# Tail of the last attention head: PSUM bank layout, score ring depth and PE issue order in `pe_last`

A Trainium2 kernel in raw Bass, reviewed for correctness before it was run.

## The reference

~~~python
import numpy as np
import jax
import jax.numpy as jnp
def _softmax(x, axis=-1):
    return jax.nn.softmax(x, axis=axis)
def _gelu(x):
    return jax.nn.gelu(x, approximate=True)
def _silu(x):
    return jax.nn.silu(x)
def _sigmoid(x):
    return jax.nn.sigmoid(x)
def _layernorm(x, axis=-1, eps=1e-05):
    m = jnp.mean(x, axis=axis, keepdims=True)
    v = jnp.var(x, axis=axis, keepdims=True)
    return (x - m) / jnp.sqrt(v + eps)
def _scatter_add(tgt, idx, src, axis=0):
    return tgt.at[idx].add(src)
def _segment_sum(src, seg, n):
    return jax.ops.segment_sum(src, seg, n)
kernel_name = 'mk_prb_d1_jaxref_r4_4993da'
def setup_inputs(seed: int=0):
    np.random.seed(seed)
    _w = jnp.asarray
    def _L0_attn_setup():
        import jax, jax.numpy as jnp
        import numpy as np
        EMBED_DIM = 256
        NUM_HEADS = 16
        HEAD_DIM = EMBED_DIM // NUM_HEADS
        LN_EPS = 1e-05
        def _layernorm(x, g, b):
            mu = jnp.mean(x, axis=-1, keepdims=True)
            var = jnp.mean(jnp.square(x - mu), axis=-1, keepdims=True)
            return (x - mu) * jax.lax.rsqrt(var + LN_EPS) * g + b
        key = jax.random.key(seed)
        ks = jax.random.split(key, 5)
        N, L, C = (32, 577, EMBED_DIM)
        x = jax.random.normal(ks[0], (N, L, C), dtype=jnp.float32)
        ln1_g = jnp.ones((C,), dtype=jnp.float32)
        ln1_b = jnp.zeros((C,), dtype=jnp.float32)
        w_in = jax.random.normal(ks[1], (3 * C, C), dtype=jnp.float32) * C ** (-0.5)
        b_in = jax.random.normal(ks[2], (3 * C,), dtype=jnp.float32) * 0.02
        w_out = jax.random.normal(ks[3], (C, C), dtype=jnp.float32) * C ** (-0.5)
        b_out = jax.random.normal(ks[4], (C,), dtype=jnp.float32) * 0.02
        return {'x': x, 'ln1_g': ln1_g, 'ln1_b': ln1_b, 'w_in': w_in, 'b_in': b_in, 'w_out': w_out, 'b_out': b_out}
    _L0_attn_in = _L0_attn_setup()
    def _L0_ffn_setup():
        import jax, jax.numpy as jnp
        import numpy as np
        EMB = 256
        FF = 4 * EMB
        def _ternary(w):
            scale = jnp.maximum(jnp.mean(jnp.abs(w)), 1e-08)
            w_t = jnp.clip(jnp.round(w / scale), -1.0, 1.0)
            return w + jax.lax.stop_gradient(w_t - w)
        key = jax.random.key(seed)
        kx, k1, k2, kb1, kb2 = jax.random.split(key, 5)
        x = jax.random.normal(kx, (4, 512, EMB), dtype=jnp.float32)
        lim1 = 1.0 / np.sqrt(EMB)
        lim2 = 1.0 / np.sqrt(FF)
        W1 = jax.random.uniform(k1, (FF, EMB), jnp.float32, -lim1, lim1)
        b1 = jax.random.uniform(kb1, (FF,), jnp.float32, -lim1, lim1)
        W2 = jax.random.uniform(k2, (EMB, FF), jnp.float32, -lim2, lim2)
        b2 = jax.random.uniform(kb2, (EMB,), jnp.float32, -lim2, lim2)
        return {'x': x, 'W1': W1, 'b1': b1, 'W2': W2, 'b2': b2}
    _L0_ffn_in = _L0_ffn_setup()
    _d = {'L0_attn_x': _L0_attn_in['x'], 'L0_attn_ln1_g': _L0_attn_in['ln1_g'], 'L0_attn_ln1_b': _L0_attn_in['ln1_b'], 'L0_attn_w_in': _L0_attn_in['w_in'], 'L0_attn_b_in': _L0_attn_in['b_in'], 'L0_attn_w_out': _L0_attn_in['w_out'], 'L0_attn_b_out': _L0_attn_in['b_out'], 'L0_ffn_W1': _L0_ffn_in['W1'], 'L0_ffn_b1': _L0_ffn_in['b1'], 'L0_ffn_W2': _L0_ffn_in['W2'], 'L0_ffn_b2': _L0_ffn_in['b2']}
    _x0 = _d['L0_attn_x']
    _d['L0_attn_x'] = jax.random.normal(jax.random.fold_in(jax.random.key(seed), 1), (2, 2048, 256), dtype=_x0.dtype)
    del _x0
    return _d
def reference(L0_attn_x, L0_attn_ln1_g, L0_attn_ln1_b, L0_attn_w_in, L0_attn_b_in, L0_attn_w_out, L0_attn_b_out, L0_ffn_W1, L0_ffn_b1, L0_ffn_W2, L0_ffn_b2):
    def _L0_attn_ref(x, ln1_g, ln1_b, w_in, b_in, w_out, b_out):
        import jax, jax.numpy as jnp
        import numpy as np
        EMBED_DIM = 256
        NUM_HEADS = 16
        HEAD_DIM = EMBED_DIM // NUM_HEADS
        LN_EPS = 1e-05
        def _layernorm(x, g, b):
            mu = jnp.mean(x, axis=-1, keepdims=True)
            var = jnp.mean(jnp.square(x - mu), axis=-1, keepdims=True)
            return (x - mu) * jax.lax.rsqrt(var + LN_EPS) * g + b
        N, L, C = x.shape
        H, D = (NUM_HEADS, HEAD_DIM)
        z = _layernorm(x, ln1_g, ln1_b)
        qkv = z @ w_in.T + b_in
        q, k, v = jnp.split(qkv, 3, axis=-1)
        k = q
        def heads(t):
            return t.reshape(N, L, H, D).transpose(0, 2, 1, 3)
        q, k, v = (heads(q), heads(k), heads(v))
        scale = 1.0 / np.sqrt(D).astype(np.float32)
        scores = jnp.einsum('nhld,nhsd->nhls', q, k) * scale
        attn = jax.nn.softmax(scores, axis=-1)
        out = jnp.einsum('nhls,nhsd->nhld', attn, v)
        out = out.transpose(0, 2, 1, 3).reshape(N, L, C)
        return out @ w_out.T + b_out
    def _L0_ffn_ref(x, W1, b1, W2, b2):
        import jax, jax.numpy as jnp
        import numpy as np
        EMB = 256
        FF = 4 * EMB
        def _ternary(w):
            scale = jnp.maximum(jnp.mean(jnp.abs(w)), 1e-08)
            w_t = jnp.clip(jnp.round(w / scale), -1.0, 1.0)
            return w + jax.lax.stop_gradient(w_t - w)
        h = jnp.einsum('bsd,fd->bsf', x, _ternary(W1)) + b1
        h = jax.nn.gelu(h, approximate=False)
        out = jnp.einsum('bsf,df->bsd', h, _ternary(W2)) + b2
        return out
    x = L0_attn_x
    xn = _layernorm(x, axis=-1)
    x = x + _L0_attn_ref(xn, L0_attn_ln1_g, L0_attn_ln1_b, L0_attn_w_in, L0_attn_b_in, L0_attn_w_out, L0_attn_b_out) + _L0_ffn_ref(xn, L0_ffn_W1, L0_ffn_b1, L0_ffn_W2, L0_ffn_b2)
    return x
_drawn_inputs = setup_inputs
def setup_inputs(seed=0):
    import zlib
    import numpy as np
    out = dict(_drawn_inputs(seed))
    spreads = {'L0_attn_ln1_g': (1.0, 0.6), 'L0_attn_ln1_b': (0.0, 0.8)}
    factors = {'L0_attn_w_in': 8.0,
     'L0_attn_b_in': 8.0,
     'L0_attn_w_out': 8.0,
     'L0_attn_b_out': 64.0,
     'L0_ffn_b1': 25.32,
     'L0_ffn_b2': 64.0}
    for name, (base, spread) in spreads.items():
        noise = np.random.default_rng([zlib.crc32(name.encode()), seed]).standard_normal(out[name].shape)
        drawn = base * np.exp(spread * noise) if base else spread * noise
        out[name] = jnp.asarray(drawn.astype(out[name].dtype))
    for name, factor in factors.items():
        out[name] = (out[name] * factor).astype(out[name].dtype)
    return out
~~~

## The kernel before

This version passed the check below.

Parts that the change does not touch are left out, as marked.

~~~python
from contextlib import ExitStack
import concourse.bass as bass
from concourse import mybir
F32 = mybir.dt.float32
F16 = mybir.dt.float16
I32 = mybir.dt.int32
ALU = mybir.AluOpType
ACT = mybir.ActivationFunctionType
AX = mybir.AxisListType
ds = bass.ds
P = 128
EPS = 1e-5
BANK = 512
ROT = 3
ROWS = 48
KROWS = 50
TILE = 64
TOP = 2.0 ** 12
SHIFT = 2.0 ** 15
EXPONENT = 0x7F800000
XS = 256.0
HTOP = 2.0 ** 14
AHEAD = 2
STEPS = 4
WARM = 16
PERIOD = "BBAPBBAPBBAPBBAP"
def wait(eng, sem, value):
    if not isinstance(value, int) or value > 0:
        eng.wait_ge(sem, value)
def attention_ffn(nc, x, cols, rows, w_qv, w_o, w_1, w_2, ident, out):
    NB, L, C = x.shape
    FF = w_1.shape[1] // (C // P)
    D = 16
    H = C // D
    NH = NB * H
    KC = C // P
    KF = FF // P
    NBLK = L // P
    NCH = L // BANK
    TG = BANK // P
    NT = NB * L // P
    NG = NT // TG
    HC = P // D
    NPER = NBLK // 2
    NA = NBLK * (NCH // 2)
    NE = NBLK * NCH
    W = 2 * BANK
    HALF = BANK // 2
    SCALE = 1.0 / float(D) ** 0.5
# ... lines 50 to 52 left out
    q_dram = nc.dram_tensor("q_parts", (2, C, NB * L), F16, kind="Internal").ap()
    o_dram = nc.dram_tensor("o_heads", (NH, NCH, 2 * D, BANK), F32, kind="Internal").ap()
    r_dram = nc.dram_tensor("o_recip", (NH, NCH, BANK), F32, kind="Internal").ap()
    ctx = ExitStack()
    with ctx:
        def sb(name, shape, dt=F32):
            return ctx.enter_context(nc.sbuf_tensor(name, shape, dt))
        def sem(name):
            return ctx.enter_context(nc.semaphore(name))
# ... lines 62 to 165 left out
        sums = [t[0:r, 0:n] for t, (r, n) in zip(spread, shapes)]
        rsum = [t[0:r, 2 * P:2 * P + n] for t, (r, n) in zip(spread, shapes)]
        NT0 = KC * NCH
        NTILE = NT0 + NCH
        HR = P - D
        o_tile = [below_sb[:, n, :] for n in range(4)]
        r_tile = [scr[:, n, :] for n in range(4)]
        o_rest = [flat(t)[0:HR, n * BANK:(n + 1) * BANK] for t in (xn, qt) for n in range(2)]
        r_rest = [f32(t, n)[0:HR, :] for t in (w1t, w2t) for n in range(2)]
        on = [hid[:, n, :].bitcast(F16).rearrange("p (s n) -> p s n", s=2) for n in range(NT0)] + [x1, x2] + on_k
        on_rest = [scr[0:HR, n, :].bitcast(F16).rearrange("p (s n) -> p s n", s=2) for n in range(NCH)]
        o_last = [qp[:, k, :, :].rearrange("p s n -> p (s n)").bitcast(F32) for k in range(2)]
        def o_parts(g, k):
            if g < NCH:
                return on[KC * g + k]
            return on_rest[g - NCH] if k else on[NT0 + g - NCH]
        ps = ctx.enter_context(nc.psum_tensor("ps", [P, 8 * BANK], F32))
        def bank(b, n=1):
            return ps[:, b * BANK:(b + n) * BANK]
        tr_x = [bank(0), bank(1)]
        tr_f = bank(2)
        pq = [bank(4), bank(5)]
        pf = [bank(6), bank(7)]
        bound_q, bound_v, b_wv = pq[0][:, 0:C], pq[0][:, C:2 * C], pq[1][:, 0:C]
        total = [pf[0][:, 0:1], tr_x[0][:, 0:1]]
        bound_o = tr_x[1][:, 0:C]
        b_wq, sum_b1 = pq[1][:, C:C + KC], pq[1][:, C + KC:C + KC + 1]
        pa = [bank(0, 2), bank(2, 2)]
        pb = [bank(4), bank(5), bank(7)]
        pv = bank(6)
        pv_last = [bank(6), bank(0)]
        py = [bank(2), bank(3)]
        pl = [bank(1)] * (3 * TG) + [bank(4), bank(5), bank(7), bank(6)]
        s_id = sem("ident_loaded")
        s_col = sem("columns_loaded")
        s_row = sem("rows_loaded")
        s_wqv = sem("wq_wv_loaded")
        s_wo = sem("wo_loaded")
        s_w = [sem("w1_loaded"), sem("w2_loaded")]
        s_c = sem("ones_done")
        s_pc = sem("pool_constants")
        s_pad = sem("key_units_copied")
        s_x = [sem(f"x_loaded{g}") for g in range(NG)]
        s_idh = sem("ident_f16_done")
        s_abs = sem("q_bound_abs")
        s_qb = sem("q_bound_psum")
        s_sg = sem("sigma_dve")
        s_wa = sem("weight_abs_sums")
        s_wp = sem("weight_scales")
        s_wd = sem("weight_dve")
        s_ln = sem("ln_dve")
        s_rs = sem("ln_pool")
        s_xb = sem("resid_bias")
        s_wqs = sem("wq_scaled")
        s_wvs = sem("wv_scaled")
        s_wqp = sem("wq_part2")
        s_wvp = sem("wv_part2")
        s_tr = sem("transposed")
        s_x1 = sem("x1")
        s_x2 = sem("x2")
        s_fc = sem("factor_columns")
        s_fp = sem("factor_replicas")
        s_ft = sem("factors_transposed")
# ... lines 229 to 278 left out
        BETWEEN = (0, 1, 3, 5)
        BETWEEN_LAST = (1, 2, 3, 4, 5, 6)
        ROWS_AT = (2, 1, 1, 0)
        ROWS_AT_LAST = (2, 2, 2, 0)
        EARLY = 6
        HALF_GROUPS = NG // NB // 2
        HALF_STEPS = NBLK // 2
        assert HALF_STEPS + len(BETWEEN) * (NG - 1 - NG // NB) + EARLY + len(BETWEEN_LAST) == NA
        assert HALF_STEPS == len(BETWEEN) * HALF_GROUPS
        FILL = 2
        def row_step(h, a):
            if h:
                return a // 2, a % 2
            if a < HALF_STEPS:
                return a, 0
            if a < 2 * HALF_STEPS:
                return a - HALF_STEPS, 1
            return a // 2, a % 2
        def tile(c):
            return TILE * (c % 2)
        def a_step(eng, h, v, a):
            pair = pa[a % 2]
            wait(eng, s_r, NA * h + a - 1)
            blk, side = row_step(h, a)
            for j in range(2):
                c = 2 * side + j
                r = tile(c)
                mm = eng.matmul(pair[:, j * BANK:(j + 1) * BANK], key[v][r:r + ROWS, blk * P:(blk + 1) * P],
                                qry[v][r:r + ROWS, c * BANK:(c + 1) * BANK], start=True, stop=True)
            mm.then_inc(s_a, 1)
        MAX_AT = 56
        EVAC_AT = 4
        TURNS = NE + 1
        assert ROT * TURNS % len(pb) == 0
        def ring_bank(k, i, last):
            return pb[(TURNS * k + i + (i >= MAX_AT and not last)) % len(pb)]
        def max_bank(k):
            return pb[(TURNS * ((k + ROT - 1) % ROT) + MAX_AT) % len(pb)][:, 0:P // 2].bitcast(F16)
        def max_transpose(eng, h, k):
            eng.wait_ge(s_mp, 2 * h + 2)
            wait(eng, s_e, NE * (h - 1) + MAX_AT - len(pb) + 1)
            eng.transpose(max_bank(k)[0:2 * NBLK, 0:P], max_split[:, :, :].rearrange("p s k -> p (s k)"), idh[:, :]).then_inc(s_mt, 1)
        def pv_half(eng, h, kb, x):
            whole = kb == 0
            if whole and x == 0:
                return
            if x == 0 or whole:
                eng.wait_ge(s_e, NE * h + NCH * (kb + 1))
                if kb % (NBLK // 2) == 0:
                    eng.wait_ge(s_vs, 2 * h + 1 + kb // (NBLK // 2))
                if kb == 0:
                    wait(eng, s_o, h)
            c0, c1 = (0, BANK) if whole else (x * HALF, (x + 1) * HALF)
            for c in range(NCH):
                mm = eng.matmul(pv[32 * c:32 * c + 2 * D, c0:c1], vst[:, kb, :],
                                prob[kb % 2][:, c * BANK + c0:c * BANK + c1], start=(kb == 0), stop=(kb == NBLK - 1 and x == 1))
            if x:
                mm.then_inc(s_pv, 1)
        def b_chunk(eng, h, v, kb, c):
            i = NCH * kb + c
            if i == 0:
                eng.wait_ge(s_mr, 32 * (h + 1))
            if h == 0 and i == 2:
                eng.wait_ge(s_ra, 2 * NG - 1)
            if i == MAX_AT + len(pb) - 1:
                eng.wait_ge(s_mc, h + 2)
            elif MAX_AT <= i < MAX_AT + len(pb) - 1:
                eng.wait_ge(s_e, NE * h + i - len(pb) + 2)
            else:
                wait(eng, s_e, NE * h + i - len(pb) + 1)
            r = tile(c)
            eng.matmul(ring_bank(v, i, False), key[v][r:r + KROWS, kb * P:(kb + 1) * P],
                       qry[v][r:r + KROWS, c * BANK:(c + 1) * BANK], start=True, stop=True).then_inc(s_b, 1)
        def pe_head(eng, j, k, fill=None):
# ... lines 353 to 356 left out
            for q in range(NPER):
                steps = iter([(1 if q + AHEAD < NPER else 2, STEPS * ((q + AHEAD) % NPER) + n) for n in range(STEPS)])
                for what in PERIOD:
                    if what == "B":
                        if i == MAX_AT:
                            max_transpose(eng, h + 1, (k + 1) % ROT)
                        b_chunk(eng, h, k % ROT, i // NCH, i % NCH)
                        i += 1
                    elif what == "P":
                        if first and kb + x <= 0:
                            for _ in range(FILL):
                                fill()
                        elif kb >= 0:
                            if first and kb == 0:
                                eng.wait_ge(s_ra, 2 * NG)
                            pv_half(eng, h, kb, x)
                        elif not first:
                            pv_half(eng, h - 1, NBLK - 1, x)
                        kb, x = kb + x, 1 - x
                    else:
                        ahead, a = next(steps)
                        if left >= ahead:
                            if a == 0:
                                eng.wait_ge(s_ld[(k + ahead) % ROT], 128 * (j + (k + ahead) // ROT + 1))
                            a_step(eng, h + ahead, (k + ahead) % ROT, a)
        def last_at(n):
            return [m for m in range(NBLK) if min(m // TG * TG + TG + 1 + m % TG, NBLK) == n]
        def last_chunk(eng, i):
            h, v = NH - 1, (NH - 1) % ROT
            kb, c = i % NBLK, i // NBLK
            if i == 0:
                eng.wait_ge(s_mr, 32 * (h + 1))
            eng.wait_ge(s_e, NE * h + i - len(pb) + 1)
            r = tile(i)
            eng.matmul(ring_bank(v, i, True), key[v][r:r + KROWS, kb * P:(kb + 1) * P],
                       qry[v][r:r + KROWS, c * BANK:(c + 1) * BANK], start=True, stop=True).then_inc(s_b, 1)
        def pv_block(eng, n):
            h, c, k0 = NH - 1, n // TG, n % TG * NCH
            eng.wait_ge(s_e, NE * h + NCH * (n + 1))
            if n == 0 or n == 2:
                eng.wait_ge(s_vs, 2 * h + 1 + n // 2)
            if k0 == 0:
                eng.wait_ge(s_o, h + max(0, c - 1))
            for j in range(NCH):
                mm = eng.matmul(pv_last[c % 2][32 * j:32 * j + 2 * D, :], vst[:, k0 + j, :],
                                prob[n % 2][:, j * BANK:(j + 1) * BANK], start=(k0 == 0), stop=(k0 == NBLK - NCH))
            mm.then_inc(s_pv, 1)
        def project(eng, n, j):
            g, t = n // 2, 2 * (n % 2) + j
            if j == 0:
                if n == 0:
                    eng.wait_ge(s_op, 1)
                if g < NCH:
                    eng.wait_ge(s_on, 3 * KC * (g + 1))
                else:
                    eng.wait_ge(s_on, 3 * (NT0 + g - NCH + 1))
                    eng.wait_ge(s_kn, g - NCH + 1)
                wait(eng, s_yd, n - 1)
            terms = [(k, a, b) for k in range(KC) for a, b in ((0, 0), (1, 0), (0, 1))]
            for m, (k, a, b) in enumerate(terms):
                rows = HR if g >= NCH and k else P
                mm = eng.matmul(py[n % 2][:, j * C:(j + 1) * C], o_parts(g, k)[0:rows, a, t * P:(t + 1) * P],
                                wop[0:rows, b, k, :], start=(m == 0), stop=(m == len(terms) - 1))
            if j:
                mm.then_inc(s_y, 1)
        def project_last(eng, m):
            c, t = m // TG, m % TG
            eng.wait_ge(s_o, NH + c)
            if m < 3 * TG:
                wait(eng, s_ld2, m)
            eng.matmul(pl[m][:, 0:C + 1], o_last[c % 2][:, t * P:(t + 1) * P], wl[:, :], start=True, stop=True).then_inc(s_yl, 1)
        def pe_last(eng):
            eng.wait_ge(s_r, NA * NH)
            eng.wait_ge(s_wl, 16 * 2 * NCH)
            for n in range(NBLK):
                for j in range(2):
                    last_chunk(eng, NCH * n + j)
                if n:
                    pv_block(eng, n - 1)
                else:
                    for x in range(2):
                        pv_half(eng, NH - 2, NBLK - 1, x)
                for j in range(2, NCH):
                    last_chunk(eng, NCH * n + j)
                for j in range(2):
                    project(eng, n, j)
                for m in last_at(n):
                    project_last(eng, m)
            pv_block(eng, NBLK - 1)
            for m in last_at(NBLK):
                project_last(eng, m)
        NPC = 4
        block = ctx.enter_context(nc.Block())
        @block.sync
        def _(sp):
            def load_x(g):
                sp.dma_start(resid[:, g * TG:(g + 1) * TG, :], x_v[g]).then_inc(s_x[g], 16)
            load_x(0)
            sp.dma_start(wqv[:, :, :, :].rearrange("p i k c -> p (i k c)"), w_qv).then_inc(s_wqv, 16)
            sp.dma_start(w2[:, :], w_2).then_inc(s_w[1], 16)
            load_x(1)
            sp.dma_start(wo[:, :, :].rearrange("p k c -> p (k c)"), w_o).then_inc(s_wo, 16)
            for g in range(2, NG):
                load_x(g)
            sp.wait_ge(s_pc, NPC)
            pads = [(k, r) for k in key for r in (ROWS, TILE + ROWS)]
            for k, r in pads[1:]:
                sp.dma_start(k[r:r + 2, :], key[0][ROWS:KROWS, :]).then_inc(s_pad, 16)
            sp.wait_ge(s_wz, 1)
            sp.wait_ge(s_sg, 8)
            for j in range(NCH):
                sp.dma_start(wl[32 * j:32 * j + D, 0:C], w_o[P - D:P, (KC - 1) * C:KC * C]).then_inc(s_wl, 16)
                sp.dma_start(wl[32 * j + D:32 * j + D + 1, C:C + 1], vsc[0:1, 0:1]).then_inc(s_wl, 16)
            def store_q(g):
                sp.wait_ge(s_q2, KC * (g + 1))
                for k in range(KC):
                    sp.dma_start(q_dram[:, k * P:(k + 1) * P, g * BANK:(g + 1) * BANK].rearrange("s p n -> p s n"),
                                 qp[:, k, :, :]).then_inc(s_qs, 16)
            def load_columns(h, v, c0, n, s):
                b, hh = h // H, h % H
# ... lines 477 to 489 left out
            def store_o(h):
                sp.wait_ge(s_o, h + 1)
                sp.dma_start(o_dram[h].rearrange("c r n -> (c r) n"), o_sb[:, :]).then_inc(s_os, 16)
            sp.wait_ge(s_pad, 16 * (2 * ROT - 1))
# ... lines 494 to 516 left out
            def load_pair(j):
                sp.wait_ge(s_rw, 16 if KC * j < NT0 else 32)
                wait(sp, s_on, 3 * 2 * (j - 1))
                for n in range(2 * j, 2 * j + 2):
                    h0, c = (n % KC * HC, n // KC) if n < NT0 else (H, n - NT0)
# ... lines 522 to 526 left out
            PIECE_AT = {H + 1: 0, H + HC + 1: 1}
            PAIR_AT = {H + 4 + j: j for j in range(NT0 // 2)}
            PAIR_AT.update({H + HC + 4 + j: NT0 // 2 + j for j in range((NTILE - NT0) // 2)})
            for h in range(1, NH):
                if h + 2 < NH:
                    sp.wait_ge(s_b, NE * h)
                    load_head(h + 2, (h + 2) % ROT)
                store_o(h - 1)
# ... lines 535 to 550 left out
            for g in range(NG):
                rows = [(0, TG)] if g + 1 < NG else [(t, t + 1) for t in range(TG)]
                sp.wait_ge(s_yd, 2 * (g + 1))
                for t0, t1 in rows:
                    wait(sp, s_ld2, TG * (g - NCH) + t1 if g >= NCH else 0)
                    sp.dma_start(out_v[g][:, t0:t1, :], resid[:, g * TG + t0:g * TG + t1, :]).then_inc(s_out, 16)
            sp.wait_ge(s_out, 16 * (NG - 1 + TG))
        @block.gpsimd
        def _(pool):
# ... lines 560 to 568 left out
            def replicate(g):
                pool.wait_ge(s_fc, 2 * (g + 1))
                wait(pool, s_ft, g)
                pool.tensor_copy(f_rep[:, :, :], f_col[:, g % 2, :].unsqueeze(2).to_broadcast((P, TG, P))).then_inc(s_fp, 1)
            rsqrt(0)
# ... lines 574 to 579 left out
            def add_bias(g):
                pool.wait_ge(s_ra, 2 * (g + 1))
                for t in range(g * TG, (g + 1) * TG):
                    last = pool.tensor_tensor(resid[:, t, :], resid[:, t, :], bias_row[:, :], ALU.add)
                last.then_inc(s_xb, 1)
            def stage(h, n):
                b, hh = h // H, h % H
                k0 = n * NBLK // 2
                pool.tensor_copy(vst[:, k0:k0 + NBLK // 2, 0:D],
                                 v_all[:, ds(b * NBLK + k0, NBLK // 2), ds(hh * D, D)]).then_inc(s_vs, 1)
            def split_max(h):
                pool.wait_ge(s_m, h + 1)
                wait(pool, s_mt, h)
                pool.tensor_tensor(max_split[:, 0, :], neg_max[:, :], unit[:, :], ALU.mult)
                pool.tensor_tensor(max_rest[:, :], neg_max[:, :], unit[:, :], ALU.mult).then_inc(s_mp, 1)
# ... lines 595 to 613 left out
            PAIR_AT = {H + 5 + j: j for j in range(NT0 // 2)}
# ... lines 615 to 624 left out
        def _(dve):
            dve.memset(ones[:, :], 1.0).then_inc(s_c, 1)
            def ternary(j, src, dst):
                n = 4 * j
                dve.wait_ge(s_wp, j + 1)
                dve.tensor_scalar(thr[:, j:j + 1], total[j], 1.0 / (FF * C), 1e-8,
                                  ALU.mult, ALU.max).then_inc(s_wd, 1)
                dve.wait_ge(s_wd, n + 1)
                dve.tensor_scalar(half[:, j:j + 1], thr[:, j:j + 1], 0.5, None, ALU.mult)
# ... lines 634 to 640 left out
            def stats_of(g):
                x = resid[:, g * TG:(g + 1) * TG, :]
                dve.wait_ge(s_x[g], 16)
                for t in range(TG):
                    last = dve.bn_stats(stats[:, t, :], x[:, t, :])
                last.then_inc(s_ln, 1)
                dve.wait_ge(s_ln, 4 * g + 1)
                dve.memset(carrier[:, :], 0.0)
                for t in range(TG):
                    last = dve.bn_aggr(mv[:, t, :], stats[:, t, :])
                last.then_inc(s_ln, 1)
                dve.wait_ge(s_ln, 4 * g + 2)
                wait(dve, s_rs, g)
                dve.tensor_scalar(veps[:, 0, :], mv[:, :, 1], EPS, None, ALU.add)
                dve.tensor_scalar(veps[:, 1, :], mv[:, :, 1], 1.0 + EPS, EPS * EPS, ALU.mult, ALU.add).then_inc(s_ln, 1)
            def norm(g):
                x = resid[:, g * TG:(g + 1) * TG, :]
                wait(dve, s_tr, g)
                dve.wait_ge(s_rs, g + 1)
                dve.tensor_tensor(f_root[:, :], veps[:, 0, :], rstd[:, 0, :], ALU.mult).then_inc(s_fc, 1)
                for t in range(TG):
                    last = dve.tensor_scalar(xn[:, t, :], x[:, t, :], mv[:, t, 0:1], rstd[:, 0, t:t + 1],
                                             ALU.subtract, ALU.mult)
                last.then_inc(s_ln, 1)
                dve.wait_ge(s_fc, 2 * g + 1)
                wait(dve, s_fp, g - 1)
                dve.scalar_tensor_tensor(out=f_col[:, g % 2, :], in0=f_root[:, :], scalar=1.0 / XS, in1=rstd[:, 1, :],
                                         op0=ALU.mult, op1=ALU.mult).then_inc(s_fc, 1)
# ... lines 669 to 674 left out
            def q_split(g):
                dve.wait_ge(s_fr, g + 1)
                for k in range(KC):
                    dve.wait_ge(s_q, KC * g + k + 1)
                    dve.tensor_tensor(qt[:, k, :], pq[k], f_row[:, :], ALU.mult).then_inc(s_qf, 1)
                wait(dve, s_qs, 16 * KC * g)
                for k in range(KC):
                    dve.wait_ge(s_qa, KC * g + k + 1)
                    dve.scalar_tensor_tensor(out=qp[:, k, 1, :], in0=qt[:, k, :], scalar=sbq_col[:, k:k + 1], in1=qp[:, k, 0, :],
                                             op0=ALU.add, op1=ALU.subtract).then_inc(s_q2, 1)
            def value(g, j):
                dve.wait_ge(s_v, 2 * g + j + 1)
                for t in range(2):
                    last = dve.scalar_tensor_tensor(out=v_all[:, g * TG + 2 * j + t, :], in0=pq[j][:, t * C:(t + 1) * C],
                                                    scalar=f_col[:, g % 2, 2 * j + t:2 * j + t + 1], in1=bvs[:, :],
                                                    op0=ALU.mult, op1=ALU.add)
                last.then_inc(s_vd, 1)
            def add_ffn(g, j):
                r = resid[:, g * TG + 2 * j:g * TG + 2 * j + 2, :]
# ... lines 694 to 696 left out
            def reach_of_q():
# ... lines 698 to 700 left out
                for k in range(KC):
                    dve.tensor_scalar(b_rep[:, k, :], ones[:, :], b_col[:, k:k + 1], None, ALU.mult)
                    last = dve.tensor_scalar(reach_rep[:, k, :], ones[:, :], reach[:, k:k + 1], None, ALU.mult)
                last.then_inc(s_sg, 1)
            def sigma():
                dve.wait_ge(s_qb, 1)
# ... lines 707 to 711 left out
                dve.tensor_scalar(bound[:, 1:2], sum_b1, float(C), None, ALU.add)
                dve.tensor_reduce(bound[:, 2:3], vbound_row[:, :], AX.X, ALU.max).then_inc(s_sg, 1)
                dve.wait_ge(s_sg, 4)
                dve.tensor_scalar(bound[:, :], bound[:, :], 2.0 ** -40, 2.0 ** 60, ALU.max, ALU.min).then_inc(s_sg, 1)
                dve.tensor_tensor(bqe_col[:, :], b_wq, bq_col, ALU.add)
                dve.tensor_tensor(bv_sum[:, :], b_wv, bv_row, ALU.add)
# ... lines 718 to 734 left out
            def out_scale():
                dve.wait_ge(s_ob, 1)
                dve.tensor_reduce(obound[:, :], bound_o, AX.X, ALU.max).then_inc(s_od, 1)
                dve.wait_ge(s_od, 1)
                dve.tensor_scalar(obound[:, :], obound[:, :], 2.0 ** -40, 2.0 ** 60, ALU.max, ALU.min).then_inc(s_od, 1)
                dve.wait_ge(s_od, 2)
                dve.tensor_scalar(ofloor[:, :].bitcast(I32), obound[:, :].bitcast(I32), EXPONENT, None,
                                  ALU.bitwise_and).then_inc(s_od, 1)
                dve.wait_ge(s_od, 3)
                dve.reciprocal(oinv[:, :], ofloor[:, :])
                dve.tensor_scalar(yun[:, :], ofloor[:, :], vun[:, 0:1], 1.0 / HTOP, ALU.mult, ALU.mult).then_inc(s_od, 1)
                dve.wait_ge(s_od, 4)
                dve.tensor_scalar(osc[:, :], oinv[:, :], HTOP, None, ALU.mult).then_inc(s_od, 1)
            def results(g, rows=None):
                for i in range(KF // 2):
                    if rows:
# ... lines 751 to 761 left out
            def max_step(h, a):
                if a == 0:
                    wait(dve, s_m, h - 1)
                dve.wait_ge(s_a, NA * h + a + 1)
                blk, side = row_step(h, a)
                dve.tensor_reduce(part_max[h % 2][:, blk, side:side + 1], pa[a % 2], AX.X, ALU.max).then_inc(s_r, 1)
            def split_max(h):
                dve.wait_ge(s_r, NA * (h + 1))
                wait(dve, s_mp, 2 * h)
                dve.tensor_reduce(neg_max[:, :], part_max[h % 2][:, :, :], AX.X, ALU.max, negate=True).then_inc(s_m, 1)
            stats_of(0)
            reach_of_q()
# ... lines 774 to 806 left out
            second_parts(g)
            value(g - 1, 1)
            first_rows(KF // 2)
            add_ffn(g - 1, 0)
            first_rows(EARLY - KF // 2)
            add_ffn(g - 1, 1)
            q_split(g)
            results(g, first_rows)
            value(g, 1)
            first_rows(STEPS * AHEAD - 1)
            add_ffn(g, 1)
            first_rows(1)
            def recip(n):
                dve.wait_ge(s_sl, 16 * (n + 1))
                dve.reciprocal(rsum[n], sums[n]).then_inc(s_rc, 1)
            for h in range(1, NH):
                for a in range(STEPS * AHEAD if h == 1 else 0, NA):
                    max_step(h, a)
                    if h == 1 and a == STEPS * AHEAD + 1:
                        add_ffn(NG - 1, 0)
                    if a == 0:
                        split_max(h - 1)
                if h in (H + 3, H + HC + 3):
                    recip(0 if h < H + HC else 1)
            split_max(NH - 1)
            def add_y(n, lasts):
                r = resid[:, 2 * n:2 * n + 2, :]
                dve.wait_ge(s_y, n + 1)
                dve.wait_ge(s_xb, n // 2 + 1)
                wait(dve, s_ld2, lasts)
                dve.scalar_tensor_tensor(out=r, in0=py[n % 2].rearrange("p (t c) -> p t c", c=C), scalar=yun[:, 0:1], in1=r,
                                         op0=ALU.mult, op1=ALU.add).then_inc(s_yd, 1)
            def normalise_rest(j):
                o = o_rest[j]
                dve.wait_ge(s_kl[j], 32)
                dve.wait_ge(s_on, 3 * NTILE)
                dve.tensor_tensor(o, o, r_rest[j], ALU.mult).then_inc(s_kp, 1)
                dve.wait_ge(s_kp, 2 * j + 1)
                dve.tensor_copy(on_rest[j][:, 0, :], o).then_inc(s_kp, 1)
                dve.wait_ge(s_kp, 2 * j + 2)
                dve.tensor_tensor(on_rest[j][:, 1, :], o, on_rest[j][:, 0, :], ALU.subtract).then_inc(s_kn, 1)
            def add_last(m, adds):
                dve.wait_ge(s_yl, m + 1)
                dve.reciprocal(r_last[:, m:m + 1], pl[m][:, C:C + 1]).then_inc(s_lr, 1)
                dve.wait_ge(s_lr, m + 1)
                dve.wait_ge(s_yd, adds)
                r = resid[:, NT // NB + m, :]
                dve.scalar_tensor_tensor(out=r, in0=pl[m][:, 0:C], scalar=r_last[:, m:m + 1], in1=r,
                                         op0=ALU.mult, op1=ALU.add).then_inc(s_ld2, 1)
            lasts = 0
            for n in range(NBLK):
                add_y(n, lasts)
                if n == 0:
                    recip(2)
                if NCH <= n < 2 * NCH:
                    normalise_rest(n - NCH)
                for m in last_at(n):
                    add_last(m, n + 1)
                    lasts += 1
            for m in last_at(NBLK):
                add_last(m, NBLK)
        @block.scalar
        def _(act):
            act.dma_start(idf[:, :], ident).then_inc(s_id, 16)
            act.dma_start(col[:, :], cols).then_inc(s_col, 16)
            act.dma_start(w1[:, :], w_1).then_inc(s_w[0], 16)
            act.dma_start(row[:, :, :].rearrange("p n c -> p (n c)"), rows.to_broadcast((P, 4 * C))).then_inc(s_row, 16)
            act.wait_ge(s_c, 1)
            act.activation(ready[:, :], ones[:, 0:1], ACT.Gelu)
# ... lines 876 to 895 left out
            def factor_rows(g):
                act.wait_ge(s_ft, g + 1)
                wait(act, s_qf, KC * g)
                act.activation(f_row[:, :], tr_f, ACT.Copy).then_inc(s_fr, 1)
            def group(g, first):
                act.wait_ge(s_tr, g + 1)
                wait(act, s_h, KF * g)
                wait(act, s_v, 2 * g)
                for k in range(KC):
                    act.activation(x1[:, k, :], tr_x[k], ACT.Copy, scale=XS).then_inc(s_x1, 1)
# ... lines 906 to 923 left out
                for k in range(KC):
                    act.wait_ge(s_qf, KC * g + k + 1)
                    act.activation(qp[:, k, 0, :], qt[:, k, :], ACT.Identity, bias=sbq_col[:, k:k + 1]).then_inc(s_qa, 1)
                wait(act, s_h2, KF // 2 * g)
                for f in range(KF):
                    act.wait_ge(s_h, KF * g + f + 1)
# ... lines 930 to 939 left out
            def evacuate(h):
                act.wait_ge(s_pv, NBLK * (h + 1))
                wait(act, s_os, 16 * h)
                act.activation(o_sb[:, :], pv, ACT.Copy).then_inc(s_o, 1)
            def copy_max(h, k):
                act.wait_ge(s_mt, h + 1)
                wait(act, s_mr, 32 * h)
                act.activation(max_rows[:, :], max_bank(k)[0:2 * NBLK, 0:P], ACT.Copy).then_inc(s_mc, 1)
            def evacuate_last(c):
                act.wait_ge(s_pv, NBLK * (NH - 1) + TG * (c + 1))
                wait(act, s_yl, TG * (c - 1))
                act.activation(o_last[c % 2], pv_last[c % 2], ACT.Copy).then_inc(s_o, 1)
            def head(h, k, first=False, last=False):
                for i in range(NE):
                    kb, c = i // NCH, i % NCH
                    act.wait_ge(s_b, NE * h + i + 1)
                    if c == 0 and not (first and kb < 2):
                        act.wait_ge(s_pv, NBLK * h + kb - 1)
                    act.activation(prob[kb % 2][:, c * BANK:(c + 1) * BANK], ring_bank(k, i, last), ACT.Exp,
                                   scale=exp_scale).then_inc(s_e, 1)
                    if i == EVAC_AT and not first:
                        evacuate(h - 1)
# ... lines 962 to 973 left out
        def _(pe):
            def down_products(g, passes):
                for tiles in passes:
                    for f in range(KF):
                        if len(tiles) > 1 and f % 2 == 0:
                            pe.wait_ge(s_h2, KF // 2 * g + f // 2 + 1)
                        for t in tiles:
# ... lines 981 to 983 left out
                            if f == KF - 1 and t % 2:
                                mm.then_inc(s_f, 1)
                            yield t, f
            def ffn_down(g, between=None):
# ... lines 988 to 991 left out
            def abs_total(j):
                pe.wait_ge(s_wa, j + 1)
                pe.matmul(total[j], ones[:, :], wabs[:, j:j + 1], start=True, stop=True).then_inc(s_wp, 1)
            def part_products(out, rows, cols, n):
                terms = [(k, i, j) for k in range(KC) for i, j in ((0, 0), (0, 1), (1, 0))]
                for m, (k, i, j) in enumerate(terms):
# ... lines 998 to 1000 left out
            def values(g, j):
# ... lines 1002 to 1004 left out
                for t in range(2 * j, 2 * j + 2):
                    mm = part_products(pq[j][:, (t % 2) * C:(t % 2 + 1) * C],
                                       lambda k, i, n: xp[n][:, k, t * P:(t + 1) * P],
                                       lambda k, i, n: wvp[:, i, k, :], C)
                mm.then_inc(s_v, 1)
            def factor_transposes(g):
                pe.wait_ge(s_fp, g + 1)
                wait(pe, s_fr, g)
                for t in range(TG):
                    mm = pe.transpose(tr_f[:, t * P:(t + 1) * P], f_rep[:, t, :], idf[:, :])
                mm.then_inc(s_ft, 1)
            def step_count(g):
                return len(BETWEEN) * (min(max(0, g - HALF_GROUPS), HALF_GROUPS) + max(0, g - NG // NB))
            def group(g, between=None, between_down=None):
                pe.wait_ge(s_ln, 4 * g + 4)
                wait(pe, s_x2, KC * g)
                if g == 1:
                    pe.wait_ge(s_wd, 5)
                    pe.wait_ge(s_od, 1)
                wait(pe, s_r, step_count(g))
                for k in range(KC):
                    for t in range(TG):
                        mm = pe.transpose(tr_x[k][:, t * P:(t + 1) * P], xn[:, t, k * P:(k + 1) * P], idf[:, :])
                mm.then_inc(s_tr, 1)
                first = g == 0
                if first:
# ... lines 1031 to 1035 left out
                else:
                    values(g - 1, 1)
                    ffn_down(g - 1, between_down)
                wait(pe, s_vd, 2 * g)
                pe.wait_ge(s_x2, KC * (g + 1))
                pe.wait_ge(s_fr, g + 1)
                for o in range(KC):
                    mm = part_products(pq[o], lambda k, i, n: wqp[:, i, k, o * P:(o + 1) * P],
                                       lambda k, i, n: xp[n][:, k, :], BANK)
                    mm.then_inc(s_q, 1)
                if first:
                    pe.wait_ge(s_wd, 4)
                for f in range(KF):
                    if f < 2:
                        wait(pe, s_ra, 2 * (g - 1) + f + 1)
                    else:
                        pe.wait_ge(s_g, KF * g + f - 1)
                    for k in range(KC):
                        for i, part in enumerate(xp):
                            mm = pe.matmul(pf[f % 2], w1t[:, k, f * P:(f + 1) * P], part[:, k, :],
                                           start=(k == 0 and i == 0), stop=(k == KC - 1 and i == 1))
                    mm.then_inc(s_h, 1)
                    if first and f == 1:
                        abs_total(1)
                        pe.wait_ge(s_oa, 1)
                        for k in range(KC):
                            mm = pe.matmul(bound_o, ones[:, :], abso[:, k, :], start=(k == 0), stop=(k == KC - 1))
                        mm.then_inc(s_ob, 1)
                    if f == 3:
                        values(g, 0)
# ... lines 1066 to 1119 left out
def kernel(L0_attn_x, L0_attn_ln1_g, L0_attn_ln1_b, L0_attn_w_in, L0_attn_b_in, L0_attn_w_out, L0_attn_b_out,
# ... lines 1121 to 1141 left out
    args = [nc.dram_tensor(f"in_{n}", a.shape, mybir.dt.from_np(a.dtype), kind="ExternalInput").ap()
            for n, a in arrays.items()]
    out = nc.dram_tensor("out", tuple(L0_attn_x.shape), F32, kind="ExternalOutput").ap()
# ... lines 1145 to 1148 left out
~~~

## The change

The last head has no following head to prepare, so its score ring is widened from three PSUM banks to four (`pb_last`). The extra bank comes from folding the two output-projection banks `py` into one. With four banks the PE can issue all four score chunks of a block before the previous block's value products, which keeps ScalarE's exponentials fed. The end of `pe_last` is reordered so that projection work fills the wait for the final exponentials ahead of the last `pv_block`, and `pv_last` and `pl` are renumbered to suit.

~~~diff
--- before.py
+++ after.py
@@ -192,11 +192,12 @@
         b_wq, sum_b1 = pq[1][:, C:C + KC], pq[1][:, C + KC:C + KC + 1]
         pa = [bank(0, 2), bank(2, 2)]
         pb = [bank(4), bank(5), bank(7)]
         pv = bank(6)
-        pv_last = [bank(6), bank(0)]
-        py = [bank(2), bank(3)]
-        pl = [bank(1)] * (3 * TG) + [bank(4), bank(5), bank(7), bank(6)]
+        pv_last = [bank(0), bank(6)]
+        py = bank(2)
+        pb_last = [bank(3), bank(7), bank(4), bank(5)]
+        pl = [bank(1)] * (3 * TG) + [bank(4), bank(5), bank(7), bank(3)]
         s_id = sem("ident_loaded")
         s_col = sem("columns_loaded")
         s_row = sem("rows_loaded")
         s_wqv = sem("wq_wv_loaded")
@@ -310,9 +311,11 @@
         EVAC_AT = 4
         TURNS = NE + 1
         assert ROT * TURNS % len(pb) == 0
         def ring_bank(k, i, last):
-            return pb[(TURNS * k + i + (i >= MAX_AT and not last)) % len(pb)]
+            if last:
+                return pb_last[i % len(pb_last)]
+            return pb[(TURNS * k + i + (i >= MAX_AT)) % len(pb)]
         def max_bank(k):
             return pb[(TURNS * ((k + ROT - 1) % ROT) + MAX_AT) % len(pb)][:, 0:P // 2].bitcast(F16)
         def max_transpose(eng, h, k):
             eng.wait_ge(s_mp, 2 * h + 2)
@@ -385,19 +388,19 @@
             h, v = NH - 1, (NH - 1) % ROT
             kb, c = i % NBLK, i // NBLK
             if i == 0:
                 eng.wait_ge(s_mr, 32 * (h + 1))
-            eng.wait_ge(s_e, NE * h + i - len(pb) + 1)
+            eng.wait_ge(s_e, NE * h + i - len(pb_last) + 1)
             r = tile(i)
             eng.matmul(ring_bank(v, i, True), key[v][r:r + KROWS, kb * P:(kb + 1) * P],
                        qry[v][r:r + KROWS, c * BANK:(c + 1) * BANK], start=True, stop=True).then_inc(s_b, 1)
         def pv_block(eng, n):
             h, c, k0 = NH - 1, n // TG, n % TG * NCH
             eng.wait_ge(s_e, NE * h + NCH * (n + 1))
             if n == 0 or n == 2:
                 eng.wait_ge(s_vs, 2 * h + 1 + n // 2)
-            if k0 == 0:
-                eng.wait_ge(s_o, h + max(0, c - 1))
+            if k0 == 0 and c:
+                eng.wait_ge(s_o, h + c - 1)
             for j in range(NCH):
                 mm = eng.matmul(pv_last[c % 2][32 * j:32 * j + 2 * D, :], vst[:, k0 + j, :],
                                 prob[n % 2][:, j * BANK:(j + 1) * BANK], start=(k0 == 0), stop=(k0 == NBLK - NCH))
             mm.then_inc(s_pv, 1)
@@ -410,13 +413,13 @@
                     eng.wait_ge(s_on, 3 * KC * (g + 1))
                 else:
                     eng.wait_ge(s_on, 3 * (NT0 + g - NCH + 1))
                     eng.wait_ge(s_kn, g - NCH + 1)
-                wait(eng, s_yd, n - 1)
+                wait(eng, s_yd, n)
             terms = [(k, a, b) for k in range(KC) for a, b in ((0, 0), (1, 0), (0, 1))]
             for m, (k, a, b) in enumerate(terms):
                 rows = HR if g >= NCH and k else P
-                mm = eng.matmul(py[n % 2][:, j * C:(j + 1) * C], o_parts(g, k)[0:rows, a, t * P:(t + 1) * P],
+                mm = eng.matmul(py[:, j * C:(j + 1) * C], o_parts(g, k)[0:rows, a, t * P:(t + 1) * P],
                                 wop[0:rows, b, k, :], start=(m == 0), stop=(m == len(terms) - 1))
             if j:
                 mm.then_inc(s_y, 1)
         def project_last(eng, m):
@@ -428,23 +431,25 @@
         def pe_last(eng):
             eng.wait_ge(s_r, NA * NH)
             eng.wait_ge(s_wl, 16 * 2 * NCH)
             for n in range(NBLK):
-                for j in range(2):
+                for j in range(NCH):
                     last_chunk(eng, NCH * n + j)
                 if n:
                     pv_block(eng, n - 1)
                 else:
                     for x in range(2):
                         pv_half(eng, NH - 2, NBLK - 1, x)
-                for j in range(2, NCH):
-                    last_chunk(eng, NCH * n + j)
-                for j in range(2):
-                    project(eng, n, j)
-                for m in last_at(n):
-                    project_last(eng, m)
-            pv_block(eng, NBLK - 1)
-            for m in last_at(NBLK):
+                project(eng, n, 0)
+                if n == NBLK - 1:
+                    for m in last_at(n) + last_at(NBLK)[:1]:
+                        project_last(eng, m)
+                    pv_block(eng, n)
+                project(eng, n, 1)
+                if n < NBLK - 1:
+                    for m in last_at(n):
+                        project_last(eng, m)
+            for m in last_at(NBLK)[1:]:
                 project_last(eng, m)
         NPC = 4
         block = ctx.enter_context(nc.Block())
         @block.sync
@@ -833,9 +838,9 @@
                 r = resid[:, 2 * n:2 * n + 2, :]
                 dve.wait_ge(s_y, n + 1)
                 dve.wait_ge(s_xb, n // 2 + 1)
                 wait(dve, s_ld2, lasts)
-                dve.scalar_tensor_tensor(out=r, in0=py[n % 2].rearrange("p (t c) -> p t c", c=C), scalar=yun[:, 0:1], in1=r,
+                dve.scalar_tensor_tensor(out=r, in0=py.rearrange("p (t c) -> p t c", c=C), scalar=yun[:, 0:1], in1=r,
                                          op0=ALU.mult, op1=ALU.add).then_inc(s_yd, 1)
             def normalise_rest(j):
                 o = o_rest[j]
                 dve.wait_ge(s_kl[j], 32)
~~~

## The check

The check is the build for the chip, then a run in the instruction-level simulator with its race detector on. The run must end, and the outputs must be finite and agree with the reference within bounds. The ways it can end:

A. it passes
B. a data race: two accesses to the same memory (SBUF, PSUM or DRAM) that nothing orders, a PSUM bank conflict among them
C. a semaphore race: a wait that different increments can meet, or an increment or clear that is not ordered with a wait and can change what the wait sees
D. deadlock or hang: instructions wait on each other for ever, whether the build finds the cycle, the simulator stops, or the run times out
E. NaN or inf turns up in an output or on the way
F. wrong values: finite, but they differ from the reference by more than the check allows
G. a read of memory that was never written or still holds another tile's data, or an access out of bounds
H. the build refuses the kernel: no space, an operand or instruction that the hardware rules do not allow, or a check of the builder such as low-precision accumulation
I. the chip stops the program with an error

## The review, before the run

Sizes: NBLK=16, NCH=4, TG=4, NH=32, NE=64. The last head is h=31 with v=1.

**Ring entry from head 30: safe.** Head 30 has k=0, so its chunks 61, 62 and 63 sit in `pb[(i+1)%3]`, which is banks 7, 4 and 5. The new ring is banks 3, 7, 4, 5.
- Chunk 0 takes bank 3, formerly half of `pa[1]`. `eng.wait_ge(s_r, NA * NH)` covers DVE's last read of it.
- Chunks 1, 2 and 3 wait for `s_e` at 64·31−2, 64·31−1 and 64·31, which are exactly the exps of chunks 61, 62 and 63.
- From chunk 4 on, `i - len(pb_last) + 1` names the exp four chunks back, in the same bank.
- The max transpose for head 31 uses bank 7. Head 30's chunk 58 already waits on `s_mc` before reusing that bank.
- ScalarE reads through the same `ring_bank(k, i, last)`.

**`pv_last` swap: safe.**
- c=0 uses bank 0, covered by the `s_r` wait.
- c=1 uses bank 6 and waits `s_o` ≥ 31, which is `evacuate(30)`.
- c=2 and c=3 wait for 32 and 33, which are `evacuate_last(0)` and `evacuate_last(1)`.

**`prob` halves: safe.** Exp block kb waits for `pv_block(kb-2)`. `last_chunk(4n+3)` needs `s_e` ≥ 64·31+4n, the same value `pv_block(n-1)` needs, so issuing all four chunks first adds no cycle.

**Single `py` bank: safe.** `wait(eng, s_yd, n)` holds `project(n, 0)` until `add_y(n-1)` has read bank 2. The start flag of j=1 clears written-bits only, and the j=0 group is already closed, so its data stays.

**`pl`: safe.** Items 12 to 15 take banks 4, 5, 7 and 3. They wait for `evacuate_last(3)`, which follows every `pv_block` and so every exp.

**Issue order at n=15: the least trustworthy place.** `last_at(n)` gives m=n−5 for n=5..15, so `last_at(15)` is [10] and `last_at(16)` is [11, 12, 13, 14, 15]. The PE now issues in this order:
1. `project(15, 0)`
2. `project_last(10)`
3. `project_last(11)`, from `last_at(n) + last_at(NBLK)[:1]`
4. `pv_block(15)`
5. `project(15, 1)`, the only matmul that raises `s_y` to 16

`project_last(11)` still uses bank 1, because 11 < 3·TG. It therefore runs `wait(eng, s_ld2, m)` with m=11. `s_ld2` is raised once per `add_last`, so 11 means that `add_last(10)` has finished on DVE.

DVE's order was not changed. At n=15 it runs `add_y(n, lasts)` first and `for m in last_at(n): add_last(m, n + 1)` after it. `add_y(15)` begins with `dve.wait_ge(s_y, n + 1)`, which is `s_y` ≥ 16. `add_last(10)` stands behind it in DVE's stream and also waits for `s_yd` ≥ 16.

The cycle is:
- PE stands at `project_last(11)` with `s_ld2` at 10, needing `add_last(10)`.
- `add_last(10)` stands behind `add_y(15)`.
- `add_y(15)` needs `s_y` = 16 from `project(15, 1)`.
- `project(15, 1)` stands behind `project_last(11)` on the PE.

Nothing else shown raises `s_ld2` or `s_y`. Both are explicit waits in in-order engine streams, so no scheduler can move one past the other. ScalarE then also stops at `evacuate_last(3)`, since `pv_block(15)` never issues, and SP never finishes its stores.

The old order escaped this because both halves of `project(15)` came before `project_last(10)`, and `project_last(11)` came later still. For n<15 the new order also keeps `project(n, 1)` ahead of `project_last`, and `project_last(n-5)` needs only `add_last(n-6)` from the previous DVE trip.

No earlier race, unwritten read or illegal operand was found. The arithmetic of the terms is unchanged.

Chances: A 3%, B 2%, C 1%, D 92%, E 0.5%, F 0.5%, G 0.5%, H 0.3%, I 0.2%.
Forecast: D

## The result

The version deadlocked.

~~~text
DeadlockException: Deadlock detected!
simulate(): machine quiescent with 40 timeline(s) still parked — deadlock:
  core 0 I-22627: parked on DeviceAcquire { device: Engine { engine: PE, component: WAIT_STAGE }, role: OTHER, parts: DeviceParts { mask: 65535, mode: 0 } }
  core 0 I-22627: parked on SemWait { wait: SyncWait { sync_type: semaphore, id: 192, ant_name: Some("y_last_added"), wait_mode: sem_ge_imm, wait_value: Some(11), wait_reg: None }, receive_overhead_ns: 29 }
  core 0 I-22629: parked on DeviceAcquire { device: Engine { engine: PE, component: WAIT_STAGE }, role: OTHER, parts: DeviceParts { mask: 65535, mode: 0 } }
  core 0 I-22630: parked on DeviceAcquire { device: Engine { engine: PE, component: WAIT_STAGE }, role: OTHER, parts: DeviceParts { mask: 65535, mode: 0 } }
  core 0 I-22631: parked on DeviceAcquire { device: Engine { engine: PE, component: WAIT_STAGE }, role: OTHER, parts: DeviceParts { mask: 65535, mode: 0 } }
  core 0 I-22632: parked on DeviceAcquire { device: Engine { engine: PE, component: WAIT_STAGE }, role: OTHER, parts: DeviceParts { mask: 65535, mode: 0 } }
  core 0 I-22633: parked on DeviceAcquire { device: Engine { engine: PE, component: WAIT_STAGE }, role: OTHER, parts: DeviceParts { mask: 65535, mode: 0 } }
  core 0 I-22634: parked on DeviceAcquire { device: Engine { engine: PE, component: WAIT_STAGE }, role: OTHER, parts: DeviceParts { mask: 65535, mode: 0 } }
  core 0 I-22635: parked on DeviceAcquire { device: Engine { engine: PE, component: WAIT_STAGE }, role: OTHER, parts: DeviceParts { mask: 65535, mode: 0 } }
  core 0 I-22640: parked on DeviceAcquire { device: Engine { engine: PE, component: ISSUE_QUEUE }, role: OTHER, parts: DeviceParts { mask: 65535, mode: 0 } }
  core 0 I-22661: parked on SemWait { wait: SyncWait { sync_type: semaphore, id: 96, ant_name: Some("barrier_Pool_Activation_PE_DVE_SP_gather"), wait_mode: sem_ge_imm, wait_value: Some(4), wait_reg: None }, receive_overhead_ns: 8 }
  core 0 I-3966: parked on SemWait { wait: SyncWait { sync_type: semaphore, id: 188, ant_name: Some("y_psum"), wait_mode: sem_ge_imm, wait_value: Some(16), wait_reg: None }, receive_overhead_ns: 11 }
  core 0 I-629: parked on SemWait { wait: SyncWait { sync_type: semaphore, id: 192, ant_name: Some("y_last_added"), wait_mode: sem_ge_imm, wait_value: Some(12), wait_reg: None }, receive_overhead_ns: 0 }
~~~

## The repair

A later version passed the same check. Against the failing version:

~~~diff
--- before.py
+++ after.py
@@ -854,27 +854,32 @@
                 dve.wait_ge(s_yl, m + 1)
                 dve.reciprocal(r_last[:, m:m + 1], pl[m][:, C:C + 1]).then_inc(s_lr, 1)
                 dve.wait_ge(s_lr, m + 1)
                 dve.wait_ge(s_yd, adds)
                 r = resid[:, NT // NB + m, :]
                 dve.scalar_tensor_tensor(out=r, in0=pl[m][:, 0:C], scalar=r_last[:, m:m + 1], in1=r,
                                          op0=ALU.mult, op1=ALU.add).then_inc(s_ld2, 1)
             lasts = 0
             for n in range(NBLK):
+                if n == NBLK - 1:
+                    for m in last_at(n) + last_at(NBLK)[:1]:
+                        add_last(m, n)
+                        lasts += 1
                 add_y(n, lasts)
                 if n == 0:
                     recip(2)
                 if NCH <= n < 2 * NCH:
                     normalise_rest(n - NCH)
-                for m in last_at(n):
-                    add_last(m, n + 1)
-                    lasts += 1
-            for m in last_at(NBLK):
+                if n < NBLK - 1:
+                    for m in last_at(n):
+                        add_last(m, n + 1)
+                        lasts += 1
+            for m in last_at(NBLK)[1:]:
                 add_last(m, NBLK)
         @block.scalar
         def _(act):
             act.dma_start(idf[:, :], ident).then_inc(s_id, 16)
             act.dma_start(col[:, :], cols).then_inc(s_col, 16)
             act.dma_start(w1[:, :], w_1).then_inc(s_w[0], 16)
             act.dma_start(row[:, :, :].rearrange("p n c -> p (n c)"), rows.to_broadcast((P, 4 * C))).then_inc(s_row, 16)
             act.wait_ge(s_c, 1)
             act.activation(ready[:, :], ones[:, 0:1], ACT.Gelu)
~~~

## Which parts matter

Each of these was run through the same check:

- only the part of the repair at lines 863 to 863 (from `add_y(n, lasts)`) of the failing version: failed with a data race ("RaceCondition: Single-core race (core 0) / READ(recip_last) without proper synchronization with prior op WRITE(recip_last) which is DVE instruction #1422, but this READ is only synchronized with DVE instructions through #1421. / Prior Instruction I-3979 : DVE Reciprocal wait:S[y_last_psum]>=11 out=[dt.float32@recip_last_set+10:[[16, 128], [1, 1]]] in=[dt.float32@ps_set+768:[[4096, 128], [1, 1]]]  update:S[last_recip]++1")
- only the part of the repair at lines 868 to 871 (from `for m in last_at(n):`) of the failing version: deadlocked, as before

## Why

**The lines.** The change rewrote the PE order for the last trip, n=15, in `pe_last`:

- `project(eng, n, 0)`
- `for m in last_at(n) + last_at(NBLK)[:1]:` with `project_last(eng, m)`
- `pv_block(eng, n)`
- `project(eng, n, 1)`

`last_at` puts m at n = min(m+5, 16). The list is therefore [10] plus [11], and `project_last(11)` runs before `project(15, 1)`. The DVE loop kept its order: `add_y(n, lasts)` first, `add_last(m, n + 1)` after it.

**PE stream, in code order.** `project_last(11)` is the waiter and comes first. `pv_block(15)` follows, and then `project(15, 1)`, the holder of the sixteenth `s_y` increment. Since 11 < 3·TG, `project_last(11)` reuses bank 1 and runs `wait(eng, s_ld2, m)` with m=11.

**DVE stream, in code order.** `add_y(15)` is the waiter and comes first, with `dve.wait_ge(s_y, n + 1)`, that is 16. `add_last(10)`, the holder of the eleventh `s_ld2` increment, comes after it.

By then `add_last(0)` to `add_last(9)` have raised `s_ld2` to 10, and `project(0, 1)` to `project(14, 1)` have raised `s_y` to 15. Each engine needs an increment that stands behind the other's waiting instruction.

**The message.**
- `y_last_added` at 11 is `project_last(11)`, because that wait's value is m.
- `y_psum` at 16 is `add_y(15)`.
- `y_last_added` at 12 is the store of g=6, where `TG * (g - NCH) + t1` is 4·2+4. It is a victim.
- The PE lines parked on `WAIT_STAGE` and `ISSUE_QUEUE`, apart from that of I-22627 itself, are the queue behind the blocked instruction.

**What the repair does.** It issues `add_last(10)` and `add_last(11)` before `add_y(15)`. From the PE, `add_last(10)` then needs only `s_yl` ≥ 11, from `project_last(10)`, which the PE has already passed. That raises `s_ld2` to 11 and releases `project_last(11)`, `pv_block(15)` and `project(15, 1)`.

The argument also drops from `n + 1` to `n`. With 16, `dve.wait_ge(s_yd, adds)` would wait for `add_y(15)` further down the same stream. The weaker wait still orders the data: `add_last(10)` and `add_last(11)` touch `resid` rows 26 and 27, which `add_y(13)` wrote, and `s_yd` ≥ 15 covers that. This removes the cycle and does not merely hide it.

**What the runs of parts decide.**
- With only the insertion before `add_y(n, lasts)`, the deadlock message gave way to a race on `recip_last`. The old loops then run `add_last(10)` a second time. The named write, `recip_last_set+10` with `S[y_last_psum]>=11`, fits m=10. On the second pass `dve.wait_ge(s_lr, m + 1)` is already met by the first pass, so it no longer orders the read after the new reciprocal.
- With only the guard `if n < NBLK - 1:` and `last_at(NBLK)[1:]`, it deadlocked as before.

So the insertion breaks the cycle, and the guard and `[1:]` stop each item from running twice. Both are needed. The bank renumbering, the four-bank ring and the single `py` have nothing to do with the fault: the passing version keeps them.

**Not settled.** Only 13 of the 40 parked timelines are printed, so ScalarE's place is not shown. A PE-side cure, dropping `+ last_at(NBLK)[:1]` and the matching `[1:]`, should also break the cycle by the same count, but it is not run.

## On a chip

It would hang a chip: the waits form an unsatisfiable cycle between two instruction streams. The Trainium skill's "Debugging Trainium Hangs" page names an unsatisfiable set of semaphore waits as a cause of hangs, and its TensorE page says matmuls keep program order and only weight loads are pulled ahead, so `project(15, 1)` cannot slip past the wait. No chip run is shown.

## The review in hindsight

The review named the fault and the letter. The deciding step was to write out the new PE order at n=15 with numbers, "`last_at(15)` is [10] and `last_at(16)` is [11, 12, 13, 14, 15]". It then set that order against the unchanged DVE order: "`add_last(10)` stands behind it in DVE's stream". The message printed the predicted pair of waits, 11 on `y_last_added` and 16 on `y_psum`.

The review also noted that `add_last(10)` "also waits for `s_yd` ≥ 16". That is a second hold on the same trip, and the repair had to lower it, so moving the call alone would not have been enough.

Its safety claims for the banks and for `prob` fit the repaired version, which passed with those parts unchanged. The remark that ScalarE stops at `evacuate_last(3)` follows from the code, but none of the printed parked lines confirms it.

## What to carry to other kernels

When the issue order of one engine changes, write the new order of that trip beside the unchanged order of every engine it exchanges semaphores with, and check that no wait needs an increment standing behind a partner's wait that in turn, directly or through other engines, needs an increment standing behind the first wait. Give special trips such as the last one their own trace, since the steady-state trips can be sound while the moved item is not. When work is moved earlier, recompute the wait values it carries and remove it from its old place: the run with only the insertion repeated items, and a counter already past its value no longer ordered the second pass.
